# A change to a kernel

A Trainium2 kernel in raw Bass. Each change is traced through the code before it is run; then its result is given, and at the end why.

## The inputs

From the reference program:

~~~python
kernel_name = 'mk_cond_resid_d4_seqx_r4_b38c88'
~~~

The reference program's inputs, by name, type and shape:

~~~text
x: float32 [128, 64, 256]
cond_1024: float32 [128, 256]
itok_BxS_2_50255: int32 [128, 64]
L0_cond_W_z: float32 [256, 256]
L0_cond_U_z: float32 [256, 256]
L0_cond_C_z: float32 [256, 256]
L0_cond_b_z: float32 [256]
L0_cond_W_r: float32 [256, 256]
L0_cond_U_r: float32 [256, 256]
L0_cond_C_r: float32 [256, 256]
L0_cond_b_r: float32 [256]
L0_cond_W: float32 [256, 256]
L0_cond_U: float32 [256, 256]
L0_cond_C: float32 [256, 256]
L0_cond_b: float32 [256]
L1_cond_time_maa_k: float32 [256]
L1_cond_time_maa_r: float32 [256]
L1_cond_w_recept: float32 [256, 256]
L1_cond_w_key: float32 [16, 256, 512]
L1_cond_w_value: float32 [16, 512, 256]
L2_cond_W: float32 [256, 512]
L2_cond_b: float32 [256]
L2_cond_alpha: float32 [256]
L3_cond_Wx: float32 [256, 256]
L3_cond_Wh: float32 [256, 256]
L3_cond_b: float32 [256]
~~~

## The kernel

This version passes the check below. Parts that the changes do not touch are left out, as marked.

~~~python
import numpy as np
from contextlib import ExitStack
import concourse.bass as bass
import concourse.mybir as mybir
F32 = mybir.dt.float32
F32R = mybir.dt.float32r
I32 = mybir.dt.int32
ALU = mybir.AluOpType
ACT = mybir.ActivationFunctionType
AX = mybir.AxisListType
P = 128
B, T, D = 128, 64, 256
K = D // P
W = K * B
NP = T // 2
E, F = 16, 512
C = B * T // E
FT = F // P
ST = C // P
NSLOT = E * C
HASH = 5099 % E
NVEC = 8
V_BZ, V_BR, V_BH, V_MK, V_MR, V_B2, V_AL, V_B3 = range(NVEC)
C_R, C_Z, C_H = range(3)
U_R, U_Z, U_H, L2_H, L3_H = range(5)
S_R, S_Z, S_H, S_REC, S_L2, S_L3 = range(6)
HI, LO = 0, 1
AHEAD = 4
EARLY = 4
RA = 10
def wait_past(eng, sem, count):
    if not isinstance(count, int) or count > 0:
        eng.wait_ge(sem, count)
def exists(m, end=NP, start=0):
    return not isinstance(m, int) or start <= m < end
def build(nc, x, cond, ids, cmats, mats, smats, vecs, w_key, w_value, out, rows, yrows):
    with ExitStack() as ctx:
        scope = [ctx]
        def sb(name, shape, dt=F32):
            return scope[0].enter_context(nc.sbuf_tensor(name, shape, dt))
        def sem(name):
            return ctx.enter_context(nc.semaphore(name))
        bank = [ctx.enter_context(nc.psum_tensor(f"bank{i}", [P, 512], F32)) for i in range(8)]
        def pair_of(bk):
            return bk[:, :].rearrange("p (o s b) -> p o s b", o=K, s=2)
        xs = sb("xs", [P, (T + 1) * W])
        wm = sb("wm", [P, 5, K, D])
        wr = sb("wr", [P, 6, 2, K, D], F32R)
        vec = sb("vec", [P, NVEC, K])
# ... lines 50 to 53 left out
        dx2 = [sb("dx2", [P, 2 * W])]
# ... lines 55 to 75 left out
        wvr = sb("wvr", [P, 2, 2, FT, D], F32R)
        with ExitStack() as phase:
            scope[0] = phase
            wsrc = sb("wsrc", [P, 6, K, D])
# ... lines 80 to 88 left out
            row = sb("row", [P, 4, D])
        with ExitStack() as phase:
            scope[0] = phase
            einr = sb("einr", [P, 2, K, C], F32R)
# ... lines 93 to 96 left out
        phases.close()
        with ExitStack() as phase:
            scope[0] = phase
            dx2.append(sb("dx2_even", [P, 2 * W]))
            xr.append(sb("xr_even", [P, 2 * W]))
            xrs.append(sb("xrs_odd", [P, 2, 2, K, B], F32R))
            rr_on = sb("rr_on", [P, (NP - EARLY) * 2 * W])
            yrow = sb("yrow", [P, 4, D])
            x2s = sb("x2s", [P, 2, 2, K, B], F32R)
            x3s = sb("x3s", [P, 2, 2, K, B], F32R)
            h2 = sb("h2", [P, 2, W])
            h3 = sb("h3", [P, 4, W])
            leak_t = sb("leak_t", [P, W])
            g2 = sb("g2", [P, W])
            gz, pre, hl = sb("gz", [P, W]), sb("pre", [P, W]), sb("hl", [P, W])
        x0_in, x_in, c_in, id_in = sem("x0_in"), sem("x_in"), sem("c_in"), sem("id_in")
        cm_in = [sem(f"cm_in_{g}") for g in "rzh"]
        um_in, ws_in, wrest_in = sem("um_in"), sem("ws_in"), sem("wrest_in")
        zfill, zeros_set = sem("zfill"), sem("zeros_set")
        consts, const_step, warmed = sem("consts"), sem("const_step"), sem("warmed")
        leak_ready = sem("leak_ready")
        route_step = sem("route_step")
        total_ready, before_mm, slots_ready = sem("total_ready"), sem("before_mm"), sem("slots_ready")
        v_mm, v_ready = sem("v_mm"), sem("v_ready")
        ws_hi, ws_lo = sem("ws_hi"), sem("ws_lo")
        x_hi, x_lo = sem("x_hi"), sem("x_lo")
        h_ready = sem("h_ready")
# ... lines 124 to 134 left out
        einT_mm, ein_hi, ein_lo = sem("einT_mm"), sem("ein_hi"), sem("ein_lo")
        h_mm, rel_ready, sq_ready = sem("h_mm"), sem("rel_ready"), sem("sq_ready")
        hid_hi, hid_lo = sem("hid_hi"), sem("hid_lo")
        o_mm, o_ready = sem("o_mm"), sem("o_ready")
        y_out = [sem("y_out0"), sem("y_out1")]
        idy_ready = sem("idy_ready")
        gath = [sem(f"gath{i}") for i in range(4)]
        dx2_ready, xr_ready, xr_hi, xr_lo = sem("dx2_ready"), sem("xr_ready"), sem("xr_hi"), sem("xr_lo")
        rec_mm, rec_sig, yT_mm, ry_ready = sem("rec_mm"), sem("rec_sig"), sem("yT_mm"), sem("ry_ready")
        x2_ready, x2_hi, x2_lo = sem("x2_ready"), sem("x2_hi"), sem("x2_lo")
        x3_ready, x3_hi, x3_lo = sem("x3_ready"), sem("x3_hi"), sem("x3_lo")
        x2_used, x3_used = sem("x2_used"), sem("x3_used")
        h2_ready, h3_ready, hl_ready = sem("h2_ready"), sem("h3_ready"), sem("hl_ready")
        g_mm, g_sig, gz_ready, pre_ready = sem("g_mm"), sem("g_sig"), sem("gz_ready"), sem("pre_ready")
        p3_mm, out_ready, stored = sem("p3_mm"), sem("out_ready"), sem("stored")
        pool_paced = sem("pool_paced")
        FIRST = 4
        def loads_of(n):
            if isinstance(n, int) and n < FIRST:
                return 16
            return (n - (FIRST - 2)) * 16
        ZPARTS = 4
        ZR = NSLOT // ZPARTS
        def at(t):
            return bass.ds(t * W + W, W)
        def pair(n, before=0):
            return bass.ds(n * 2 * W + (1 - before) * W, 2 * W)
        def half(k):
            return slice(k * B, (k + 1) * B)
        def split_of(tile):
            return lambda c, k: tile[:, c, :, k, :]
        def parity(q):
            return (q + RA) % 2
        def rr_of(n):
            if isinstance(n, int) and n < EARLY:
                return rr[:, n, :]
            return rr_on[:, bass.ds((n - EARLY) * 2 * W, 2 * W)]
        def over_pairs(eng, pair_c):
            for n in range(-AHEAD, 4):
                pair_c(n, n % 2, n // 2, True)
            full = (NP - RA - 1) // 2
            with eng.Fori(2, full) as i:
                pair_c(2 * i, 0, i, True)
                pair_c(2 * i + 1, 1, i, True)
            for n in range(2 * full, 2 * full + 2):
                pair_c(n, n % 2, n // 2, True)
            with eng.Fori(full + 1, NP // 2 - 2) as i:
                pair_c(2 * i, 0, i, False)
                pair_c(2 * i + 1, 1, i, False)
            for n in range(NP - AHEAD, NP + 2):
                pair_c(n, n % 2, n // 2, True)
        block = ctx.enter_context(nc.Block())
        @block.sync
        def _(sp):
            sp.dma_start(xs[:, 0:W], cond).then_inc(c_in, 16)
            sp.dma_start(vec[:, :, :], vecs).then_inc(c_in, 16)
            sp.dma_start(xs[:, pair(0)], x[:, 0:2 * W]).then_inc(x0_in, 16)
            sp.dma_start(wsrc[:, 0:3, :, :], smats[:, 0:3, :, :]).then_inc(ws_in, 16)
            sp.dma_start(wm[:, U_R:U_H + 1, :, :], mats[:, U_R:U_H + 1, :, :]).then_inc(um_in, 16)
            sp.dma_start(xs[:, W + 2 * W:W + FIRST * 2 * W], x[:, 2 * W:FIRST * 2 * W]).then_inc(x_in, 16)
            sp.wait_ge(zeros_set, 1)
            for i in range(ZPARTS):
                sp.dma_start(rows[i * ZR:(i + 1) * ZR, :].rearrange("(p s) d -> p s d", p=P),
                             zeros[:, :].unsqueeze(1).broadcast_to([P, ZR // P, D])).then_inc(zfill, 16)
            sp.dma_start(yrows[NSLOT:NSLOT + 1, :], zeros[0:1, :]).then_inc(zfill, 16)
            with sp.Fori(FIRST, NP) as n:
                sp.wait_ge(x_in, loads_of(n) - 16)
                sp.dma_start(xs[:, pair(n)], x[:, bass.ds(n * 2 * W, 2 * W)]).then_inc(x_in, 16)
            sp.dma_start(wsrc[:, 3:6, :, :], smats[:, 3:6, :, :]).then_inc(wrest_in, 16)
            sp.dma_start(wm[:, L2_H:L3_H + 1, :, :], mats[:, L2_H:L3_H + 1, :, :]).then_inc(wrest_in, 16)
            def load_kv(e, u):
                sp.dma_start(wkv[:, u, 0, :], w_key[:, bass.ds(e * K * F, K * F)]).then_inc(kv_in[u], 16)
                sp.dma_start(wkv[:, u, 1, :], w_value[:, bass.ds(e * FT * D, FT * D)]).then_inc(kv_in[u], 16)
            def load_rows(e, u):
                sp.dma_start(ein[:, :, :],
                             rows[bass.ds(e * C, C), :].rearrange("(s p) d -> p s d", p=P)).then_inc(ein_in[u], 16)
            def store(e, u):
                sp.wait_ge(o_ready, (e + 1) * 2)
                sp.dma_start(yrows[bass.ds(e * C, C), :].rearrange("(s p) d -> p s d", p=P),
                             yo[:, u, :, :]).then_inc(y_out[u], 16)
            load_kv(0, 0)
            load_kv(1, 1)
            for u in range(4):
                sp.wait_ge(scat[u], 16 * (T // 4))
            load_rows(0, 0)
            sp.wait_ge(einT_mm, K)
            load_rows(1, 1)
            with sp.Fori(1, E // 2) as n:
                for u in range(2):
                    sp.wait_ge(w_lo, (2 * n + u - 1) * 2)
                    load_kv(2 * n + u, u)
                    sp.wait_ge(einT_mm, (2 * n + u) * K)
                    load_rows(2 * n + u, u)
                    store(2 * n + u - 2, u)
            for e in range(E - 2, E):
                store(e, e % 2)
            with sp.Fori(0, NP) as n:
                sp.wait_ge(out_ready, n + 1)
                sp.dma_start(out[:, bass.ds(n * 2 * W, 2 * W)], xs[:, pair(n)]).then_inc(stored, 16)
            sp.wait_ge(stored, 16 * NP)
        @block.tensor
        def _(pe):
            gates = [bank[0:2], bank[2:4], bank[4:6]]
            MISC, TR = bank[6], bank[7]
            def prod32(dst, w, rhs, start=False, ready=None):
                for k in range(K):
                    if ready:
                        pe.wait_ge(ready[0], ready[1] + k + 1)
                    for o in range(K):
                        mm = pe.matmul(dst(o), w[:, k, o * P:(o + 1) * P], rhs(k),
                                       start=start and o == 0 and k == 0, stop=k == K - 1, skip_group_check=True)
                return mm
            def receptance(n, p, bk, banks):
                pe.wait_ge(xr_lo, n + 1)
                wait_past(pe, rec_sig, n + 1 - banks)
                prod_split(bk, S_REC, split_of(xrs[p])).then_inc(rec_mm, 1)
            def prod_split(bk, m, rhs, first=0, last=6 * K):
                passes = [(o, k, a, b) for o in range(K) for k in range(K) for a, b in ((HI, HI), (HI, LO), (LO, HI))]
                for o, k, a, b in passes[first:last]:
                    mm = pe.matmul(pair_of(bk)[:, o, :, :], wr[:, m, a, k, o * P:(o + 1) * P], rhs(b, k),
                                   start=(o, k, a, b) == (0, 0, HI, HI), stop=False, skip_group_check=True)
                return mm
            def step_of(bk, s):
                return lambda o: pair_of(bk)[:, o, s, :]
            def keep_warm(count, w, bk=5):
                for _ in range(count):
                    pe.matmul(bank[bk][:, 0:P], w[:, 0:P], w[:, 0:P], start=True, stop=True)
# ... lines 262 to 264 left out
            for g, m in enumerate((C_R, C_Z, C_H)):
                pe.wait_ge(cm_in[m], 16)
                prod32(lambda o: gates[g][1][:, half(o)], wc[:, m, :, :], lambda k: xs[:, half(k)], True)\
                    .then_inc(v_mm, 1)
                if g == 0:
# ... lines 270 to 272 left out
            def turn_rows(t):
                pe.wait_ge(xk_ready, t + 1)
                wait_past(pe, row_ready, t)
                for k in range(K):
                    mm = pe.transpose(TR[:, k * P:(k + 1) * P], xk[:, half(k)], ident[:, :])
                mm.then_inc(tr_mm, 1)
# ... lines 279 to 321 left out
            TT, HB, OB = bank[0:2], bank[2:4], bank[4:8]
            def turn_in(e, u, n):
                pe.wait_ge(ein_in[u], (n + 1) * 16)
                wait_past(pe, ein_lo, e * K)
                for k in range(K):
                    for s in range(ST):
                        mm = pe.transpose(TT[k][:, s * P:(s + 1) * P], ein[:, s, k * P:(k + 1) * P], ident[:, :])
                    mm.then_inc(einT_mm, 1)
            def hidden(e, u):
                pe.wait_ge(w_lo, e * 2 + 1)
                for f in range(FT):
                    wait_past(pe, rel_ready, e * FT + f - 1)
                    for k in range(K):
                        if f == 0:
                            pe.wait_ge(ein_lo, e * K + k + 1)
                        for a, b in ((HI, HI), (HI, LO), (LO, HI)):
                            mm = pe.matmul(HB[f % 2][:, :], wkr[:, u, a, k, f * P:(f + 1) * P], einr[:, b, k, :],
                                           start=k == 0 and (a, b) == (HI, HI), stop=k == K - 1 and a == LO)
                    mm.then_inc(h_mm, 1)
            def project(e, u):
                pe.wait_ge(w_lo, (e + 1) * 2)
                wait_past(pe, o_ready, (e - 1) * 2)
                for f in range(FT):
                    pe.wait_ge(hid_lo, e * FT + f + 1)
                    for s in range(ST):
                        for a, b in ((HI, HI), (HI, LO), (LO, HI)):
                            mm = pe.matmul(OB[2 * u + s // 2][:, (s % 2) * D:(s % 2 + 1) * D],
                                           hidr[:, a, f, s * P:(s + 1) * P], wvr[:, u, b, f, :],
                                           start=f == 0 and s % 2 == 0 and (a, b) == (HI, HI),
                                           stop=f == FT - 1 and a == LO, skip_group_check=True)
                mm.then_inc(o_mm, 1)
            def experts(i, last=False):
                for u in range(2):
                    hidden(2 * i + u, u)
                    if not (last and u):
                        turn_in(2 * i + u + 1, 1 - u, i + u)
                    project(2 * i + u, u)
            for n in range(2, EARLY):
                receptance(n, 0, MISC, 1)
            turn_in(0, 0, 0)
            pe.wait_ge(rec_sig, EARLY)
            experts(0)
            with pe.Fori(1, E // 2 - 1) as i:
                experts(i)
            experts(E // 2 - 1, last=True)
            G, Q, REC, Y = bank[0:2], bank[2:4], bank[4:6], bank[6:8]
            def turn_y(n, q, s, count):
                if s == 0:
                    wait_past(pe, ry_ready, n - 1)
                pe.wait_ge(gath[2 * q + s], count * 16)
                for k in range(K):
                    mm = pe.transpose(Y[q][:, s * W + k * B:s * W + (k + 1) * B],
                                      yrow[:, 2 * q + s, k * P:(k + 1) * P], ident[:, :])
                mm.then_inc(yT_mm, 1)
            def proj2(n, q):
                pe.wait_ge(x2_lo, n + 1)
                prod_split(G[q], S_L2, split_of(x2s)).then_inc(x2_used, 1)
            def proj3(n, q):
                pe.wait_ge(x3_lo, n + 1)
                prod_split(Q[q], S_L3, split_of(x3s)).then_inc(x3_used, 1)
            def step3(t, q, s):
                pe.wait_ge(h3_ready, t + 1)
                prod32(step_of(Q[q], s), wm[:, L3_H, :, :], lambda k: h3[:, (2 * q + s - 1) % 4, half(k)])\
                    .then_inc(p3_mm, 1)
            def step2(t, q, s):
                prod32(step_of(G[q], s), wm[:, L2_H, :, :], lambda k: h2[:, 1 - s, half(k)],
                       ready=(h2_ready, 2 * t)).then_inc(g_mm, 1)
            def pair_c(n, q, i, ahead):
                if isinstance(n, int) and n in (-2, -1):
                    keep_warm(3, ident, 0)
                full = ahead and exists(n + RA)
                if exists(n):
                    step2(2 * n, q, 0)
                if exists(n + 1):
                    proj2(n + 1, 1 - q)
                if exists(n + 3):
                    turn_y(n + 3, 1 - q, 0, i + 2 + q)
                    if full:
                        turn_y(n + 3, 1 - q, 1, i + 2 + q)
                if exists(n - 2):
                    step3(2 * n - 3, q, 1)
                if exists(n):
                    step2(2 * n + 1, q, 1)
                if exists(n - 1):
                    proj3(n - 1, 1 - q)
                if exists(n + 3) and not full:
                    turn_y(n + 3, 1 - q, 1, i + 2 + q)
                if ahead and exists(n + RA, start=RA):
                    receptance(n + RA, parity(q), REC[parity(q)], 2)
                if exists(n - 1):
                    step3(2 * n - 2, 1 - q, 0)
# ... lines 413 to 418 left out
        def _(act):
            def own_wait():
                act.wait_ge(zeros_set, 1)
# ... lines 422 to 427 left out
            MISC, TR = bank[6], bank[7]
            def split_matrix(m):
                act.activation(wr[:, m, HI, :, :], wsrc[:, m, :, :], ACT.Copy).then_inc(ws_hi, 1)
            def split_x(n, q):
                own_wait()
                if isinstance(n, int) and n == 0:
                    act.wait_ge(x0_in, 16)
                else:
                    act.wait_ge(x_in, loads_of(n))
                wait_past(act, proj_mm[2], n - 1)
                act.activation(xsp[:, q, HI, :, :, :].rearrange("p s k b -> p (s k b)"),
                               xs[:, pair(n)], ACT.Copy).then_inc(x_hi, 1)
            def row_out(t, u, sent):
                act.wait_ge(tr_mm, t + 1)
                wait_past(act, scat[u], sent * 16)
                act.activation(row[:, u, :], TR[:, 0:D], ACT.Copy).then_inc(row_ready, 1)
            def high_key(e, u, n):
                act.wait_ge(kv_in[u], (n + 1) * 32)
                wait_past(act, h_mm, (e - 1) * FT)
                act.activation(wkr[:, u, HI, :, :].rearrange("p a b -> p (a b)"), wkv[:, u, 0, :], ACT.Copy)\
                   .then_inc(key_hi, 1)
            def high_xr(n, src, p, bufs):
                act.wait_ge(xr_ready, n + 1)
                wait_past(act, rec_mm, n + 1 - bufs)
                act.activation(xrs[p][:, HI, :, :, :].rearrange("p s k b -> p (s k b)"), xr[src][:, :], ACT.Copy)\
                   .then_inc(xr_hi, 1)
            def receptance(n, bk):
                own_wait()
                act.wait_ge(rec_mm, n + 1)
                act.activation(rr_of(n).rearrange("p (s k b) -> p k s b", s=2, k=K), pair_of(bk), ACT.Sigmoid)\
                   .then_inc(rec_sig, 1)
# ... lines 459 to 516 left out
            TT, HB, OB = bank[0:2], bank[2:4], bank[4:8]
            def split_in(e):
                for k in range(K):
                    act.wait_ge(einT_mm, e * K + k + 1)
                    if k == 0:
                        wait_past(act, h_mm, e * FT)
                    act.activation(einr[:, HI, k, :], TT[k][:, :], ACT.Copy).then_inc(ein_hi, 1)
            def high_sq(e, f):
                act.wait_ge(sq_ready, e * FT + f + 1)
                act.activation(hidr[:, HI, f, :], hsq[:, f % 2, :], ACT.Copy).then_inc(hid_hi, 1)
            def expert(e, u, sent, ahead, last=False):
                for f in range(FT):
                    act.wait_ge(h_mm, e * FT + f + 1)
# ... lines 530 to 550 left out
            expert(1, 1, 0, 1)
            with act.Fori(1, E // 2 - 1) as i:
                expert(2 * i, 0, i, i + 1)
                expert(2 * i + 1, 1, i, i + 1)
            expert(E - 2, 0, E // 2 - 1, None)
            expert(E - 1, 1, E // 2 - 1, None, last=True)
            G, Q, REC = bank[0:2], bank[2:4], bank[4:6]
            for n in range(EARLY, RA):
                receptance(n, REC[n % 2])
                if n + 2 < RA:
                    high_xr(n + 2, 1 - n % 2, n % 2, 2)
            def flat(t, c):
                return t[:, c, :, :, :].rearrange("p s k b -> p (s k b)")
            def high_x2(n):
                own_wait()
                act.wait_ge(x2_ready, n + 1)
                wait_past(act, x2_used, n)
                act.activation(flat(x2s, HI), xs[:, pair(n)], ACT.Copy).then_inc(x2_hi, 1)
            def high_x3(n):
                own_wait()
                act.wait_ge(x3_ready, 2 * n + 2)
                wait_past(act, x3_used, n)
                act.activation(flat(x3s, HI), xs[:, pair(n)], ACT.Copy).then_inc(x3_hi, 1)
            def gate2(t, q, s):
                act.wait_ge(g_mm, t + 1)
                for k in range(K):
                    act.activation(g2[:, half(k)], pair_of(G[q])[:, k, s, :], ACT.Sigmoid,
                                   bias=vec[:, V_B2, k:k + 1]).then_inc(g_sig, 1)
            def state2(t, s):
                for k in range(K):
                    act.wait_ge(pre_ready, 2 * t + k + 1)
                    act.activation(h2[:, s, half(k)], pre[:, half(k)], ACT.Tanh).then_inc(h2_ready, 1)
            def state3(t, q, s, n):
                wait_past(act, out_ready, n - 1)
                act.wait_ge(p3_mm, t + 1)
                for k in range(K):
                    a = act.activation(h3[:, 2 * q + s, half(k)], pair_of(Q[q])[:, k, s, :], ACT.Tanh,
                                       bias=vec[:, V_B3, k:k + 1])
                a.then_inc(h3_ready, 1)
            def pair_c(n, q, i, ahead):
                if exists(n - 1):
                    high_x3(n - 1)
                if exists(n):
                    gate2(2 * n, q, 0)
                if exists(n - 2):
                    state3(2 * n - 4, q, 0, n - 2)
                if exists(n):
                    state2(2 * n, 0)
                if ahead and exists(n + RA, start=RA):
                    high_xr(n + RA, 1 - parity(q), parity(q), 2)
                if exists(n - 2):
                    state3(2 * n - 3, q, 1, n - 2)
                if exists(n):
                    gate2(2 * n + 1, q, 1)
                if exists(n + 2):
                    high_x2(n + 2)
                if exists(n):
                    state2(2 * n + 1, 1)
                if ahead and exists(n + RA, start=RA):
                    receptance(n + RA, REC[parity(q)])
            over_pairs(act, pair_c)
        @block.vector
        def _(dve):
            gates = [bank[0:2], bank[2:4], bank[4:6]]
            MISC = bank[6]
# ... lines 616 to 618 left out
            def link(ins):
                chain[0] += 1
                ins.then_inc(route_step, 1)
                dve.wait_ge(route_step, chain[0])
            def route():
                dve.wait_ge(id_in, 16)
                link(dve.tensor_single_scalar(id_i[:, :], id_i[:, :], E - 1, ALU.bitwise_and))
                link(dve.tensor_single_scalar(id_i[:, :], id_i[:, :], float(HASH), ALU.mult))
                link(dve.tensor_single_scalar(id_i[:, :], id_i[:, :], E - 1, ALU.bitwise_and))
                link(dve.tensor_copy(ef[:, :], id_i[:, :]))
                dve.wait_ge(consts, 1)
                link(dve.tensor_tensor(onehot[:, :, :], eidx[:, :, :],
                                       ef[:, :].unsqueeze(1).broadcast_to([P, E, T]), ALU.is_equal))
                dve.wait_ge(consts, 2)
                link(dve.tensor_tensor_scan(count[:, :], carry[:, :], onehot[:, :, :].rearrange("p e t -> p (e t)"),
                                            0.0, ALU.mult, ALU.add))
                count3 = count[:, :].rearrange("p (e t) -> p e t", t=T)
                dve.tensor_copy(total[:, :], count3[:, :, T - 1:T].rearrange("p e t -> p (e t)"))\
# ... lines 637 to 655 left out
            def low(dst, src, high, done):
                dve.tensor_tensor(dst, src, high.bitcast(F32), ALU.subtract).then_inc(done, 1)
            def low_matrix(m):
                dve.wait_ge(ws_hi, m + 1)
                low(wr[:, m, LO, :, :], wsrc[:, m, :, :], wr[:, m, HI, :, :], ws_lo)
            def low_x(n, q):
                dve.wait_ge(x_hi, n + 1)
                f = [xsp[:, q, c, :, :, :].rearrange("p s k b -> p (s k b)") for c in (HI, LO)]
                low(f[LO], xs[:, pair(n)], f[HI], x_lo)
            route()
            low_x(0, 0)
# ... lines 667 to 669 left out
            def add_cond(g, n, q):
                if isinstance(n, int) and n == 0:
                    dve.wait_ge(v_ready, g + 1)
                dve.wait_ge(proj_mm[g], n + 1)
                bk = gates[g][q]
                dve.tensor_tensor(bk[:, :], bk[:, :], v2[:, g, :, :, :].rearrange("p k s b -> p (k s b)"),
                                  ALU.add).then_inc(cond_in[g], 1)
            for g in range(3):
                add_cond(g, 0, 0)
            low_x(1, 1)
            def mix(t, u):
                dve.wait_ge(dx_ready, t + 1)
                wait_past(dve, tr_mm, t)
                for k in range(K):
                    a = dve.scalar_tensor_tensor(xk[:, half(k)], dx[:, u, half(k)], vec[:, V_MK, k:k + 1],
                                                 xs[:, bass.ds(t * W + W + k * B, B)], ALU.mult, ALU.add)
                a.then_inc(xk_ready, 1)
            def low_first(j):
                part = [(wkr, wvr)[j][:, 0, c, :, :].rearrange("p a b -> p (a b)") for c in (HI, LO)]
                dve.wait_ge((key_hi, value_hi)[j], 1)
                low(part[LO], wkv[:, 0, j, :], part[HI], w_lo)
            def mix_r(n, p, bufs):
                dve.wait_ge(dx2_ready, n + 1)
                wait_past(dve, xr_lo, n + 1 - bufs)
                xr3, dx3 = (v[p][:, :].rearrange("p (s k b) -> p s k b", s=2, k=K) for v in (xr, dx2))
                x3 = xs[:, pair(n)].rearrange("p (s k b) -> p s k b", s=2, k=K)
                for k in range(K):
                    a = dve.scalar_tensor_tensor(xr3[:, :, k, :], dx3[:, :, k, :], vec[:, V_MR, k:k + 1],
                                                 x3[:, :, k, :], ALU.mult, ALU.add)
                a.then_inc(xr_ready, 1)
            def low_xr(n, src, p):
                dve.wait_ge(xr_hi, n + 1)
                f = [xrs[p][:, c, :, :, :].rearrange("p s k b -> p (s k b)") for c in (HI, LO)]
                low(f[LO], xr[src][:, :], f[HI], xr_lo)
            def spare(t):
                if t < 3:
                    place(t + 1)
                if T - 8 <= t < T - 5:
                    low_matrix(3 + t - (T - 8))
                if t == T - 5:
                    mix_r(0, 0, 1)
                if t == T - 4:
                    low_xr(0, 0, 0)
                if t == T - 3:
                    mix_r(1, 0, 1)
                if t == T - 2:
                    low_first(0)
                    low_xr(1, 0, 0)
            def pair_a(n, q):
                for s in range(2):
# ... lines 720 to 723 left out
                    for k in range(K):
                        dve.tensor_tensor(rg[:, k, :], rg[:, k, :], hp[:, half(k)], ALU.mult).then_inc(rh_ready, 1)
                    dve.wait_ge(z_sig, t + 1)
                    dve.scalar_tensor_tensor(wh[:, :], zg[:, :, :].rearrange("p k b -> p (k b)"), 1.0, hp,
                                             ALU.subtract, ALU.mult).then_inc(wh_ready, 1)
                    if exists(t - 1, end=T):
                        mix(t - 1, 1 - s)
                    dve.wait_ge(c_tanh, t + 1)
                    c = hh[:, :, :].rearrange("p k b -> p (k b)")
                    dve.tensor_tensor(c, zg[:, :, :].rearrange("p k b -> p (k b)"), c, ALU.mult).then_inc(ph_ready, 1)
                    dve.wait_ge(wh_ready, t + 1)
                    dve.wait_ge(ph_ready, t + 1)
                    wait_past(dve, x1_ready, t)
                    for k in range(K):
                        dve.tensor_tensor(hn[:, half(k)], hh[:, k, :], wh[:, half(k)], ALU.subtract)\
                           .then_inc(h_ready, 1)
                    if exists(n + 1):
# ... lines 741 to 757 left out
            dve.wait_ge(h_ready, 2 * t + 4)
            dve.tensor_tensor(xs[:, at(t)], xs[:, at(t)], h[:, 0, :], ALU.add).then_inc(x1_ready, 1)
            dve.wait_ge(x1_ready, t + 1)
            dve.wait_ge(xk_ready, t - 1)
            dve.tensor_tensor(dx[:, 1, :], xs[:, at(t - 1)], xs[:, at(t)], ALU.subtract).then_inc(dx_ready, 1)
            mix(t, 1)
            for n in range(2, EARLY):
                mix_r(n, 0, 1)
                low_xr(n, 0, 0)
                if n == 2:
                    low_first(1)
            mix_r(EARLY, 0, 1)
            TT = bank[0:2]
            def low_in(e):
                for k in range(K):
                    dve.wait_ge(ein_hi, e * K + k + 1)
                    low(einr[:, LO, k, :], TT[k][:, :], einr[:, HI, k, :], ein_lo)
            def low_sq(e, f):
                dve.wait_ge(hid_hi, e * FT + f + 1)
                low(hidr[:, LO, f, :], hsq[:, f % 2, :], hidr[:, HI, f, :], hid_lo)
            def expert(e, last=False):
                for f in range(FT):
# ... lines 780 to 782 left out
                    wait_past(dve, hid_lo, e * FT + f - 1)
                    dve.tensor_tensor(hsq[:, f % 2, :], hrel[:, f % 2, :], hrel[:, f % 2, :], ALU.mult)\
                       .then_inc(sq_ready, 1)
                    if f > 0:
                        low_sq(e, f - 1)
                low_sq(e, FT - 1)
                if not last:
                    low_in(e + 1)
            low_in(0)
            expert(0)
            low_xr(EARLY, 0, 0)
            mix_r(EARLY + 1, 0, 1)
            with dve.Fori(1, E - 1) as e:
                expert(e)
            expert(E - 1, last=True)
            Y = bank[6:8]
            dve.wait_ge(w_lo, 2 * E)
            for n in range(EARLY + 1, RA):
                mix_r(n + 1, (n + 1 + 1) % 2, 2)
                low_xr(n, (n + 1) % 2, n % 2)
            dve.wait_ge(y_out[0], 16 * (E // 2))
            dve.wait_ge(y_out[1], 16 * (E // 2))
            dve.tensor_scalar(leak_t[:, :].rearrange("p (k b) -> p k b", k=K),
                              vec[:, V_AL, :].unsqueeze(2).broadcast_to([P, K, B]), -1.0, 1.0,
                              ALU.mult, ALU.add).then_inc(leak_ready, 1)
            dve.tensor_copy(h2[:, 1, :], xs[:, 0:W]).then_inc(h2_ready, K)
            dve.tensor_copy(h3[:, 3, :], xs[:, 0:W]).then_inc(h3_ready, 1)
            def flat(t, c):
                return t[:, c, :, :, :].rearrange("p s k b -> p (s k b)")
            def gate_y(n, q):
                dve.wait_ge(yT_mm, 2 * n + 2)
                dve.wait_ge(rec_sig, n + 1)
                dve.tensor_tensor(rr_of(n), Y[q][:, :], rr_of(n), ALU.mult).then_inc(ry_ready, 1)
            def low_x2(n):
                dve.wait_ge(x2_hi, n + 1)
                low(flat(x2s, LO), xs[:, pair(n)], flat(x2s, HI), x2_lo)
            def low_x3(n):
                dve.wait_ge(x3_hi, n + 1)
                low(flat(x3s, LO), xs[:, pair(n)], flat(x3s, HI), x3_lo)
            def decay(t, s):
                dve.wait_ge(h2_ready, 2 * t + 2)
                dve.tensor_tensor(hl[:, :], h2[:, 1 - s, :], leak_t[:, :], ALU.mult).then_inc(hl_ready, 1)
            def inner(t):
                for k in range(K):
                    dve.wait_ge(g_sig, 2 * t + k + 1)
                    dve.tensor_tensor(gz[:, half(k)], g2[:, half(k)], xs[:, bass.ds(t * W + W + k * B, B)], ALU.mult)\
                       .then_inc(gz_ready, 1)
                dve.wait_ge(hl_ready, t + 1)
                for k in range(K):
                    dve.wait_ge(gz_ready, 2 * t + k + 1)
                    dve.tensor_tensor(pre[:, half(k)], gz[:, half(k)], hl[:, half(k)], ALU.add).then_inc(pre_ready, 1)
            def add_h2(t, s):
                dve.wait_ge(h2_ready, 2 * t + 4)
                dve.tensor_tensor(xs[:, at(t)], xs[:, at(t)], h2[:, s, :], ALU.add).then_inc(x3_ready, 1)
            def pair_c(n, q, i, ahead):
                if exists(n - 1):
                    low_x3(n - 1)
                if exists(n):
                    inner(2 * n)
                if exists(n + 2):
                    gate_y(n + 2, q)
                if isinstance(n, int) and n + 2 == 0:
                    dve.wait_ge(ry_ready, 1)
                    dve.tensor_tensor(xs[:, pair(0)], xs[:, pair(0)], rr_of(0), ALU.add).then_inc(x2_ready, 1)
                if exists(n):
                    add_h2(2 * n, 0)
                    decay(2 * n + 1, 1)
                if ahead and exists(n + RA, start=RA):
                    low_xr(n + RA, 1 - parity(q), parity(q))
                if ahead and exists(n + RA + 1, start=RA + 1):
                    mix_r(n + RA + 1, parity(q), 2)
                if exists(n):
                    inner(2 * n + 1)
                if exists(n + 2):
                    low_x2(n + 2)
                if exists(n):
                    add_h2(2 * n + 1, 1)
                if exists(n + 1):
                    decay(2 * n + 2, 0)
            over_pairs(dve, pair_c)
            n = NP - 1
            dve.wait_ge(h3_ready, T + 1)
            dve.wait_ge(out_ready, n)
            dve.tensor_tensor(xs[:, pair(n)], xs[:, pair(n)], h3[:, 2:4, :].rearrange("p s w -> p (s w)"),
                              ALU.add).then_inc(out_ready, 1)
        @block.gpsimd
        def _(pool):
            def own_wait():
                pool.wait_ge(zeros_set, 1)
            pool.iota(eidx[:, :, :], [[1, E], [0, T]], base=0, channel_multiplier=0,
                      allow_small_or_imprecise_dtypes=True).then_inc(consts, 1)
            pool.memset(carry[:, :], 1.0).then_inc(const_step, 1)
            pool.memset(lower[:, :], 1.0).then_inc(const_step, 1)
            pool.memset(ident[:, :], 0.0).then_inc(const_step, 1)
            pool.wait_ge(const_step, 3)
# ... lines 878 to 885 left out
            def step_a(t, u):
                pool.wait_ge(h_ready, 2 * t + 4)
                pool.sem_inc(pool_paced, 1)
                pool.tensor_tensor(xs[:, at(t)], xs[:, at(t)], h[:, 1 - u, :], ALU.add).then_inc(x1_ready, 1)
                pool.wait_ge(x1_ready, t + 1)
                wait_past(pool, xk_ready, t - 1)
                pool.sem_inc(pool_paced, 1)
                pool.tensor_tensor(dx[:, u, :], xs[:, at(t - 1)], xs[:, at(t)], ALU.subtract).then_inc(dx_ready, 1)
            def scatter(t, u, sent):
                wait_past(pool, scat[u], sent * 16)
                pool.tensor_copy(idx[:, u:u + 1], slot_i[:, bass.ds(t, 1)]).then_inc(idx_ready, 1)
                pool.wait_ge(idx_ready, t + 1)
                pool.wait_ge(row_ready, t + 1)
                pool.sem_inc(pool_paced, 1)
                pool.indirect_dma_start(rows, bass.IndirectOffsetOnAxis(idx[:, u:u + 1], axis=0), row[:, u, :], None,
                                        bounds_check=last_slot, oob_is_err=False).then_inc(scat[u], 16)
            def deltas(n, p, bufs):
                wait_past(pool, xr_ready, n + 1 - bufs)
                own_wait()
                pool.tensor_tensor(dx2[p][:, :], xs[:, pair(n, before=1)], xs[:, pair(n)], ALU.subtract)\
                    .then_inc(dx2_ready, 1)
            def pair_a(n, q, i):
                for s in range(2):
# ... lines 909 to 921 left out
                    if isinstance(t, int) and t == T - 4:
                        deltas(1, 0, 1)
                    if isinstance(t, int) and t == T - 2:
                        deltas(2, 0, 1)
            for n in range(4):
                pair_a(n, n % 2, n // 2)
            with pool.Fori(2, NP // 2 - 2) as i:
                pair_a(2 * i, 0, i)
                pair_a(2 * i + 1, 1, i)
            for n in range(NP - 4, NP):
                pair_a(n, n % 2, n // 2)
            scatter(T - 1, 3, T // 4 - 1)
            for n in range(3, EARLY + 2):
                deltas(n, 0, 1)
            def split_weights(e, u, n):
                pool.wait_ge(kv_in[u], (n + 1) * 32)
                wait_past(pool, o_mm, e - 1)
                key, value = ([wide[:, u, c, :, :].rearrange("p a b -> p (a b)") for c in (HI, LO)]
                              for wide in (wkr, wvr))
                pool.wait_ge(key_hi, e + 1)
                pool.tensor_tensor(key[LO], wkv[:, u, 0, :], key[HI].bitcast(F32), ALU.subtract).then_inc(w_lo, 1)
                pool.sem_inc(pool_paced, 1)
                pool.tensor_copy(value[HI], wkv[:, u, 1, :]).then_inc(value_hi, 1)
                pool.wait_ge(value_hi, e + 1)
                pool.tensor_tensor(value[LO], wkv[:, u, 1, :], value[HI].bitcast(F32), ALU.subtract).then_inc(w_lo, 1)
            pool.wait_ge(w_lo, 2)
            split_weights(1, 1, 0)
            with pool.Fori(1, E // 2) as i:
                split_weights(2 * i, 0, i)
                split_weights(2 * i + 1, 1, i)
            def gather(n, q, s, done):
                t, u = 2 * n + s, 2 * q + s
                wait_past(pool, gath[u], done * 16)
                wait_past(pool, yT_mm, t - 3)
                pool.tensor_copy(idx[:, u:u + 1], slot_i[:, bass.ds(t, 1)]).then_inc(idy_ready, 1)
                pool.wait_ge(idy_ready, t + 1)
                pool.sem_inc(pool_paced, 1)
                pool.indirect_dma_start(yrow[:, u, :], None, yrows, bass.IndirectOffsetOnAxis(idx[:, u:u + 1], axis=0),
                                        bounds_check=zero_row, oob_is_err=False).then_inc(gath[u], 16)
            def add_y(n, q):
                pool.wait_ge(ry_ready, n + 1)
                if exists(n + 1):
                    pool.wait_ge(dx2_ready, n + 2)
                pool.sem_inc(pool_paced, 1)
                pool.tensor_tensor(xs[:, pair(n)], xs[:, pair(n)], rr_of(n), ALU.add).then_inc(x2_ready, 1)
            def add_h3(n, q):
                pool.wait_ge(h3_ready, 2 * n + 3)
                pool.sem_inc(pool_paced, 1)
                pool.tensor_tensor(xs[:, pair(n)], xs[:, pair(n)],
                                   h3[:, 2 * q:2 * q + 2, :].rearrange("p s w -> p (s w)"), ALU.add)\
                    .then_inc(out_ready, 1)
            def pair_c(n, q, i, ahead):
                if ahead and exists(n + RA + 1, start=RA + 1):
                    deltas(n + RA + 1, parity(q), 2)
                if exists(n + 2, start=1):
                    add_y(n + 2, q)
                if exists(n + 4):
                    for s in range(2):
                        gather(n + 4, q, s, i + 2)
                if exists(n - 2, end=NP - 1):
                    add_h3(n - 2, q)
            pool.wait_ge(w_lo, 2 * E)
            for n in range(EARLY + 2, RA + 1):
                deltas(n, (n + 1) % 2, 2)
            pool.wait_ge(y_out[0], 16 * (E // 2))
            pool.wait_ge(y_out[1], 16 * (E // 2))
            over_pairs(pool, pair_c)
def _halves(a):
    return a.reshape(K, P, -1).transpose(1, 0, 2)
def kernel(x, cond_1024, itok_BxS_2_50255, L0_cond_W_z, L0_cond_U_z, L0_cond_C_z, L0_cond_b_z, L0_cond_W_r,
           L0_cond_U_r, L0_cond_C_r, L0_cond_b_r, L0_cond_W, L0_cond_U, L0_cond_C, L0_cond_b,
           L1_cond_time_maa_k, L1_cond_time_maa_r, L1_cond_w_recept, L1_cond_w_key, L1_cond_w_value,
           L2_cond_W, L2_cond_b, L2_cond_alpha, L3_cond_Wx, L3_cond_Wh, L3_cond_b):
    import concourse.bacc as bacc
    from concourse.bass_utils import run_bass_kernel_spmd
    a = np.asarray
# ... lines 998 to 1016 left out
    args = [nc.dram_tensor(n, v.shape, mybir.dt.from_np(v.dtype), kind="ExternalInput").ap() for n, v in laid.items()]
    out = nc.dram_tensor("out", (P, T * W), F32, kind="ExternalOutput").ap()
    rows = nc.dram_tensor("rows", (NSLOT, D), F32, kind="Internal").ap()
    yrows = nc.dram_tensor("yrows", (NSLOT + 1, D), F32, kind="Internal").ap()
# ... lines 1021 to 1025 left out
~~~

## The check

Each version is built for the chip and then run in the instruction-level simulator with its race detector on. The run must end, and the outputs must be finite and agree with the reference within bounds. A version can fail by a data race, a semaphore race, a deadlock, NaN or inf, wrong values, a read of memory that it has not written, or a refusal by the build. The simulator fills memory that was never written with NaN and refuses most reads of bytes that still belong to an earlier tile. The race detector takes semaphore waits and drains, with what follows from them, as order. Queue order serves between TensorE's matmuls and transposes, except in the row-tile case below; on another engine it does not order a compute instruction's write after an earlier compute instruction's read, whatever the distance. It also counts as data races, when nothing orders them, two engines on one PSUM bank and 32-partition quadrant, reads included; two matmuls from different row tiles of one tiling mode into one bank and quadrant; and two Pool instructions in which different Q7 cores both read or both write the same 16 partitions, the cores being counted from each operand's start partition. A wait on an engine's compute instruction covers its earlier compute instructions. Most reads of SBUF or PSUM bytes last written under another tensor's name are refused, padding included.

## Change 1, to the kernel above

~~~diff
--- before.py
+++ after.py
@@ -106,9 +106,9 @@
             x3s = sb("x3s", [P, 2, 2, K, B], F32R)
             h2 = sb("h2", [P, 2, W])
             h3 = sb("h3", [P, 4, W])
-            leak_t = sb("leak_t", [P, W])
+            leak = sb("leak", [P, K])
             g2 = sb("g2", [P, W])
-            gz, pre, hl = sb("gz", [P, W]), sb("pre", [P, W]), sb("hl", [P, W])
+            gz, pre = sb("gz", [P, W]), sb("pre", [P, W])
         x0_in, x_in, c_in, id_in = sem("x0_in"), sem("x_in"), sem("c_in"), sem("id_in")
         cm_in = [sem(f"cm_in_{g}") for g in "rzh"]
         um_in, ws_in, wrest_in = sem("um_in"), sem("ws_in"), sem("wrest_in")
@@ -144,9 +144,10 @@
         x2_ready, x2_hi, x2_lo = sem("x2_ready"), sem("x2_hi"), sem("x2_lo")
         x3_ready, x3_hi, x3_lo = sem("x3_ready"), sem("x3_hi"), sem("x3_lo")
         x2_used, x3_used = sem("x2_used"), sem("x3_used")
-        h2_ready, h3_ready, hl_ready = sem("h2_ready"), sem("h3_ready"), sem("hl_ready")
+        h2_ready, h3_ready = sem("h2_ready"), sem("h3_ready")
         g_mm, g_sig, gz_ready, pre_ready = sem("g_mm"), sem("g_sig"), sem("gz_ready"), sem("pre_ready")
-        p3_mm, out_ready, stored = sem("p3_mm"), sem("out_ready"), sem("stored")
+        p3_mm, out_ready, last_stored = sem("p3_mm"), sem("out_ready"), sem("last_stored")
+        stored, summed = [sem("stored0"), sem("stored1")], [sem("summed0"), sem("summed1")]
         pool_paced = sem("pool_paced")
         FIRST = 4
         def loads_of(n):
@@ -228,10 +229,23 @@
                     store(2 * n + u - 2, u)
             for e in range(E - 2, E):
                 store(e, e % 2)
-            with sp.Fori(0, NP) as n:
-                sp.wait_ge(out_ready, n + 1)
-                sp.dma_start(out[:, bass.ds(n * 2 * W, 2 * W)], xs[:, pair(n)]).then_inc(stored, 16)
-            sp.wait_ge(stored, 16 * NP)
+            def store_x3(n, q, i):
+                wait_past(sp, stored[q], i * 16)
+                sp.wait_ge(x3_ready, 2 * n + 2)
+                sp.dma_start(out[:, bass.ds(n * 2 * W, 2 * W)], xs[:, pair(n)]).then_inc(stored[q], 16)
+            store_x3(0, 0, 0)
+            store_x3(1, 1, 0)
+            with sp.Fori(1, NP // 2 - 1) as i:
+                store_x3(2 * i, 0, i)
+                store_x3(2 * i + 1, 1, i)
+            store_x3(NP - 2, 0, NP // 2 - 1)
+            sp.wait_ge(out_ready, 1)
+            sp.dma_start(out[:, (NP - 1) * 2 * W:NP * 2 * W], xs[:, pair(NP - 1)]).then_inc(last_stored, 16)
+            sp.wait_ge(summed[0], 16 * (NP // 2))
+            sp.wait_ge(summed[1], 16 * (NP // 2 - 1))
+            sp.wait_ge(stored[0], 16 * (NP // 2))
+            sp.wait_ge(stored[1], 16 * (NP // 2 - 1))
+            sp.wait_ge(last_stored, 16)
         @block.tensor
         def _(pe):
             gates = [bank[0:2], bank[2:4], bank[4:6]]
@@ -580,8 +594,8 @@
                 for k in range(K):
                     act.wait_ge(pre_ready, 2 * t + k + 1)
                     act.activation(h2[:, s, half(k)], pre[:, half(k)], ACT.Tanh).then_inc(h2_ready, 1)
-            def state3(t, q, s, n):
-                wait_past(act, out_ready, n - 1)
+            def state3(t, q, s, i):
+                wait_past(act, summed[q], i * 16)
                 act.wait_ge(p3_mm, t + 1)
                 for k in range(K):
                     a = act.activation(h3[:, 2 * q + s, half(k)], pair_of(Q[q])[:, k, s, :], ACT.Tanh,
@@ -593,13 +607,13 @@
                 if exists(n):
                     gate2(2 * n, q, 0)
                 if exists(n - 2):
-                    state3(2 * n - 4, q, 0, n - 2)
+                    state3(2 * n - 4, q, 0, i - 1)
                 if exists(n):
                     state2(2 * n, 0)
                 if ahead and exists(n + RA, start=RA):
                     high_xr(n + RA, 1 - parity(q), parity(q), 2)
                 if exists(n - 2):
-                    state3(2 * n - 3, q, 1, n - 2)
+                    state3(2 * n - 3, q, 1, i - 1)
                 if exists(n):
                     gate2(2 * n + 1, q, 1)
                 if exists(n + 2):
@@ -697,6 +711,9 @@
                     a = dve.scalar_tensor_tensor(xr3[:, :, k, :], dx3[:, :, k, :], vec[:, V_MR, k:k + 1],
                                                  x3[:, :, k, :], ALU.mult, ALU.add)
                 a.then_inc(xr_ready, 1)
+            def deltas(n, p):
+                dve.tensor_tensor(dx2[p][:, :], xs[:, pair(n, before=1)], xs[:, pair(n)], ALU.subtract)\
+                   .then_inc(dx2_ready, 1)
             def low_xr(n, src, p):
                 dve.wait_ge(xr_hi, n + 1)
                 f = [xrs[p][:, c, :, :, :].rearrange("p s k b -> p (s k b)") for c in (HI, LO)]
@@ -798,13 +815,12 @@
             Y = bank[6:8]
             dve.wait_ge(w_lo, 2 * E)
             for n in range(EARLY + 1, RA):
-                mix_r(n + 1, (n + 1 + 1) % 2, 2)
+                deltas(n + 1, n % 2)
                 low_xr(n, (n + 1) % 2, n % 2)
+                mix_r(n + 1, n % 2, 2)
             dve.wait_ge(y_out[0], 16 * (E // 2))
             dve.wait_ge(y_out[1], 16 * (E // 2))
-            dve.tensor_scalar(leak_t[:, :].rearrange("p (k b) -> p k b", k=K),
-                              vec[:, V_AL, :].unsqueeze(2).broadcast_to([P, K, B]), -1.0, 1.0,
-                              ALU.mult, ALU.add).then_inc(leak_ready, 1)
+            dve.tensor_scalar(leak[:, :], vec[:, V_AL, :], -1.0, 1.0, ALU.mult, ALU.add).then_inc(leak_ready, 1)
             dve.tensor_copy(h2[:, 1, :], xs[:, 0:W]).then_inc(h2_ready, K)
             dve.tensor_copy(h3[:, 3, :], xs[:, 0:W]).then_inc(h3_ready, 1)
             def flat(t, c):
@@ -819,50 +835,48 @@
             def low_x3(n):
                 dve.wait_ge(x3_hi, n + 1)
                 low(flat(x3s, LO), xs[:, pair(n)], flat(x3s, HI), x3_lo)
-            def decay(t, s):
-                dve.wait_ge(h2_ready, 2 * t + 2)
-                dve.tensor_tensor(hl[:, :], h2[:, 1 - s, :], leak_t[:, :], ALU.mult).then_inc(hl_ready, 1)
-            def inner(t):
+            def add_y(n):
+                dve.wait_ge(ry_ready, n + 1)
+                dve.tensor_tensor(xs[:, pair(n)], xs[:, pair(n)], rr_of(n), ALU.add).then_inc(x2_ready, 1)
+            def inner(t, s):
                 for k in range(K):
                     dve.wait_ge(g_sig, 2 * t + k + 1)
                     dve.tensor_tensor(gz[:, half(k)], g2[:, half(k)], xs[:, bass.ds(t * W + W + k * B, B)], ALU.mult)\
                        .then_inc(gz_ready, 1)
-                dve.wait_ge(hl_ready, t + 1)
+                dve.wait_ge(h2_ready, 2 * t + 2)
                 for k in range(K):
                     dve.wait_ge(gz_ready, 2 * t + k + 1)
-                    dve.tensor_tensor(pre[:, half(k)], gz[:, half(k)], hl[:, half(k)], ALU.add).then_inc(pre_ready, 1)
+                    dve.scalar_tensor_tensor(pre[:, half(k)], h2[:, 1 - s, half(k)], leak[:, k:k + 1], gz[:, half(k)],
+                                             ALU.mult, ALU.add).then_inc(pre_ready, 1)
             def add_h2(t, s):
                 dve.wait_ge(h2_ready, 2 * t + 4)
                 dve.tensor_tensor(xs[:, at(t)], xs[:, at(t)], h2[:, s, :], ALU.add).then_inc(x3_ready, 1)
             def pair_c(n, q, i, ahead):
+                if exists(n):
+                    inner(2 * n, 0)
                 if exists(n - 1):
                     low_x3(n - 1)
-                if exists(n):
-                    inner(2 * n)
                 if exists(n + 2):
                     gate_y(n + 2, q)
-                if isinstance(n, int) and n + 2 == 0:
-                    dve.wait_ge(ry_ready, 1)
-                    dve.tensor_tensor(xs[:, pair(0)], xs[:, pair(0)], rr_of(0), ALU.add).then_inc(x2_ready, 1)
+                if ahead and exists(n + RA + 1, start=RA + 1):
+                    deltas(n + RA + 1, parity(q))
+                if exists(n + 2):
+                    add_y(n + 2)
                 if exists(n):
                     add_h2(2 * n, 0)
-                    decay(2 * n + 1, 1)
+                if exists(n):
+                    inner(2 * n + 1, 1)
                 if ahead and exists(n + RA, start=RA):
                     low_xr(n + RA, 1 - parity(q), parity(q))
-                if ahead and exists(n + RA + 1, start=RA + 1):
-                    mix_r(n + RA + 1, parity(q), 2)
-                if exists(n):
-                    inner(2 * n + 1)
                 if exists(n + 2):
                     low_x2(n + 2)
                 if exists(n):
                     add_h2(2 * n + 1, 1)
-                if exists(n + 1):
-                    decay(2 * n + 2, 0)
+                if ahead and exists(n + RA + 1, start=RA + 1):
+                    mix_r(n + RA + 1, parity(q), 2)
             over_pairs(dve, pair_c)
             n = NP - 1
             dve.wait_ge(h3_ready, T + 1)
-            dve.wait_ge(out_ready, n)
             dve.tensor_tensor(xs[:, pair(n)], xs[:, pair(n)], h3[:, 2:4, :].rearrange("p s w -> p (s w)"),
                               ALU.add).then_inc(out_ready, 1)
         @block.gpsimd
@@ -958,31 +972,21 @@
                 pool.sem_inc(pool_paced, 1)
                 pool.indirect_dma_start(yrow[:, u, :], None, yrows, bass.IndirectOffsetOnAxis(idx[:, u:u + 1], axis=0),
                                         bounds_check=zero_row, oob_is_err=False).then_inc(gath[u], 16)
-            def add_y(n, q):
-                pool.wait_ge(ry_ready, n + 1)
-                if exists(n + 1):
-                    pool.wait_ge(dx2_ready, n + 2)
+            def add_h3(n, q, i):
+                pool.wait_ge(h3_ready, 2 * n + 3)
+                pool.wait_ge(stored[q], (i + 1) * 16)
+                wait_past(pool, summed[q], i * 16)
                 pool.sem_inc(pool_paced, 1)
-                pool.tensor_tensor(xs[:, pair(n)], xs[:, pair(n)], rr_of(n), ALU.add).then_inc(x2_ready, 1)
-            def add_h3(n, q):
-                pool.wait_ge(h3_ready, 2 * n + 3)
-                pool.sem_inc(pool_paced, 1)
-                pool.tensor_tensor(xs[:, pair(n)], xs[:, pair(n)],
-                                   h3[:, 2 * q:2 * q + 2, :].rearrange("p s w -> p (s w)"), ALU.add)\
-                    .then_inc(out_ready, 1)
+                pool.dma_start(out[:, bass.ds(n * 2 * W, 2 * W)],
+                               h3[:, 2 * q:2 * q + 2, :].rearrange("p s w -> p (s w)"),
+                               accum_op=ALU.add).then_inc(summed[q], 16)
             def pair_c(n, q, i, ahead):
-                if ahead and exists(n + RA + 1, start=RA + 1):
-                    deltas(n + RA + 1, parity(q), 2)
-                if exists(n + 2, start=1):
-                    add_y(n + 2, q)
                 if exists(n + 4):
                     for s in range(2):
                         gather(n + 4, q, s, i + 2)
                 if exists(n - 2, end=NP - 1):
-                    add_h3(n - 2, q)
+                    add_h3(n - 2, q, i - 1)
             pool.wait_ge(w_lo, 2 * E)
-            for n in range(EARLY + 2, RA + 1):
-                deltas(n, (n + 1) % 2, 2)
             pool.wait_ge(y_out[0], 16 * (E // 2))
             pool.wait_ge(y_out[1], 16 * (E // 2))
             over_pairs(pool, pair_c)
~~~

### Trace

1. Hunks in order.
- Buffers: `leak_t` and `hl` go; `leak` [P, K] arrives. `g2`, `gz`, `pre` move down.
- Semaphores: `hl_ready` and the single `stored` go; `last_stored`, `stored[2]`, `summed[2]` arrive.
- SP: the loop waiting on `out_ready` becomes `store_x3`, waiting on `x3_ready`, plus a last store and final waits.
- ACT: `state3` waits on `summed[q]` instead of `out_ready`.
- DVE: gains `deltas` and `add_y`; prelude reordered; `leak` computed; `decay` removed; `inner` uses `scalar_tensor_tensor`; `pair_c` reordered; the final `out_ready` wait dropped.
- Pool: loses `add_y` and deltas from 6 on; `add_h3` becomes an accumulating DMA into `out`.

2. `leak`. `dve.tensor_scalar(leak[:, :], vec[:, V_AL, :], ...)` writes all [P, 2]. The first reader is `inner(0, 0)` behind `h2_ready` >= 2. That value comes from the DVE copy `h2[:, 1, :]`, which follows the `tensor_scalar`; a wait on it covers earlier DVE work. `leak[:, k:k+1]` is a [P, 1] fp32 pointer scalar, which the Trainium skill allows on the Vector engine, and all inputs start at partition 0. The value is h2*leak + gz, as before.

3. `inner` counts. `h2_ready` is 2 after the copy and 2t+4 after `state2(t)`, so 2t+2 means `state2(t-1)` is done; `h2[:, 1 - s]` is that state. For t=0 it is slot 1, the copy; t=1 reads slot 0; t=63 reads slot 0.
Does writing `pre` for t race with `state2(t-1)` reading it? The same wait, 2t+2, closes it.
Does `gz` of t+1 overwrite a `gz` still being read by the t instruction on the same queue? `g_sig` 2t+3 needs `step2(t+1)`, which waits `h2_ready` 2t+4, so `state2(t)`, which waited `pre_ready` 2t+2. Ordered. The same chain protects `g2`.
`state2(t)` overwrites the t-2 slot: `pre_ready` of t follows DVE's completed reads in `inner(t-1)` and `add_h2(t-2)`, and `g_mm` t+1 follows PE's.

4. `deltas` on DVE, prelude. n=5: `deltas(6, 1)`, `low_xr(5, 0, 1)`, `mix_r(6, 1, 2)`. n=6: `deltas(7, 0)`. The last reader of `dx2[0]` is `mix_r(5, 0)` on the same queue, and the old `xr_ready` wait is gone. However `low_xr(5)` waited `xr_hi` 6, and `high_xr(5)` waited `xr_ready` 6 from `mix_r(5)`. Ordered. n=7: `deltas(8, 1)` follows `low_xr(6)`, which orders `mix_r(6)`. n=9 is alike.
In `pair_c`, n=0: `deltas(11, 0)` after `mix_r(9, 0)`, closed by `low_xr(9)`. n=1: `deltas(12, 1)` after `mix_r(10, 1)`, closed by `low_xr(10)` at n=0. Last: n=20 gives `deltas(31, 0)`; n=21 has none.

5. `dx2_ready` now has two incrementers. Pool supplies 0 to 5, count 6. DVE waited for 6 in `mix_r(5)` before `deltas(6)`, so the increments cannot swap.
`dx2[1]` lies in memory of a closed phase; the lines naming that memory are left out. The old writer, Pool, had `w_lo` 2E before this write; DVE has the same wait, and it brings Pool's earlier order with it. DVE's own `low_first` reads of `wkv` increment that semaphore themselves.

6. Prelude liveness. `low_xr(5)` now precedes `mix_r(6)`. `high_xr(5)` needs `xr_ready` 6, not 7; its call is left out, but the printed ACT loop starts at 6. `high_xr(6)` needs `mix_r(6)`, issued before `low_xr(6)`. `mix_r(7)` waits `xr_lo` 6, already issued. No cycle.

7. `add_y(n)` on DVE writes x1 into x2. Readers of x1: `mix_r(n)` is ordered through `xr_ready`, `xr_hi`, `xr_lo`, `rec_mm`, `rec_sig` n+1, which `gate_y` waits for. `deltas(n+1)` reads step 2n+1, and `mix_r(n+1)` waited `dx2_ready` n+2 earlier on DVE, since deltas run at least eight pairs ahead. The Pool writes of x1 were seen through `dx_ready` in `mix`; the last step's own DVE write was followed by `x1_ready` t+1. `rr_of(n)` is closed by `ry_ready` n+1. The x2 value read in `inner` follows `low_x2`, whose `x2_hi` comes after `x2_ready`.
`add_h2` over x2: `low_x2` leads through `x2_lo`, `proj2`, `g_mm`, `g_sig` and `h2_ready`. Ordered.

8. Liveness of the new `pair_c` order. `inner(2n)` needs `gate2(2n)`, after `high_x3(n-1)` on ACT, which needs `x3_ready` 2n from DVE's previous pair and `x3_used` n-1 from `proj3(n-2)` in PE pair n-1. That needs `low_x3(n-2)`, in DVE pair n-1. Good. Is `mix_r(n+11)` too late at the end? Its reader `high_xr(n+11)` sits in ACT pair n+1. `low_xr(n+10)` needs `high_xr(n+10)`, after `state2(2n)`, whose `inner(2n)` is already issued. `receptance(n+10)` is then free. `add_y(n+2)` needs `turn_y(n+2)` of PE pair n-1. No cycle.

9. `store_x3`. Loop i=1..14 stores pairs 2..29, then 30; pairs 0 and 1 precede. `stored[0]` ends at 256, `stored[1]` at 240, matching the final waits. Each issue first waits for the preceding store on its semaphore, so no partial counts mix. `x3_ready` 2n+2 means `add_h2(2n+1)` is done. Does anything later write those bytes of `xs`? Only pair 31's final DVE add does, and pair 31 is stored after `out_ready` 1. That add waits `h3_ready` 65, downstream of `x3_lo` 32 and `step3(63)`, so the split reads are finished.

10. Accumulating DMA. It is issued on gpsimd, which the Trainium skill names as the only queue that can accumulate; source is SBUF fp32, destination DRAM fp32, each element once. The skill warns that an accumulate must wait for earlier writers of its bytes: `stored[q]` (i+1)*16 does that. n=2 passes index 0: pair 0 waits `stored[0]` 16. n=19 (q=1, i=9) passes 8: pair 17 is the ninth odd store, 144. n=32 passes 15: pair 30 waits 256. `summed` totals are 256 and 240, as SP waits.
`h3`: the data wait 2n+3 is `state3(2n+1)`. Slot reuse in pair m with index j waits `summed[q]` j*16, so pair m-2's transfer has ended. Last: n=33 waits `summed[1]` 240, pairs 1..29. PE's old reads are behind `p3_mm`.
Liveness: ACT pair n waits for `add_h3(n-4)`, in Pool pair n-2, needing `state3` of ACT pair n-2 and a store released in DVE pair n-4. The gathers ahead of it need `turn_y` of PE pair n-3. Closed.

11. Moved memory. `g2`, `gz`, `pre` are first written after the y gathers and `step2(0)`, so after the `y_out` completions; each is written by half before that half is read. Space shrinks. No removed name remains in a printed line; a use in the left-out lines cannot be seen.

12. Nothing found fails. The riskiest new access is the accumulate into `out`, closed by `pool.wait_ge(stored[q], (i + 1) * 16)`; next is DVE rewriting `dx2[p]`, closed by `low_xr`'s `xr_hi` wait. What remains is whether the builder takes the accumulate with a loop-held address. The forecast is a pass.

Verdict before the run: it passes the check (chance of passing: 85 in 100).

### Result

The version passed the check. It also gave the right result on a Trainium2 chip.

## Why change 1 passed

A near version failed with a semaphore race:

~~~text
SemaphoreRace: Pool (I-6066) waits for semaphore $200 stored >= 16, which can be met by SP (I-207) (incremented it to 16) and also by SP (I-207) (incremented it to 32): on hardware the wait may pass after either.
~~~

From that version to this one (the hunks that bear on the fault; 4 others are left out):

~~~diff
--- before.py
+++ after.py
@@ -147,5 +147,6 @@
         h2_ready, h3_ready = sem("h2_ready"), sem("h3_ready")
         g_mm, g_sig, gz_ready, pre_ready = sem("g_mm"), sem("g_sig"), sem("gz_ready"), sem("pre_ready")
-        p3_mm, out_ready, stored, summed = sem("p3_mm"), sem("out_ready"), sem("stored"), sem("summed")
+        p3_mm, out_ready, last_stored = sem("p3_mm"), sem("out_ready"), sem("last_stored")
+        stored, summed = [sem("stored0"), sem("stored1")], [sem("summed0"), sem("summed1")]
         pool_paced = sem("pool_paced")
         FIRST = 4
@@ -229,11 +230,21 @@
             for e in range(E - 2, E):
                 store(e, e % 2)
-            with sp.Fori(0, NP - 1) as n:
+            def store_x3(n, q, i):
+                wait_past(sp, stored[q], i * 16)
                 sp.wait_ge(x3_ready, 2 * n + 2)
-                sp.dma_start(out[:, bass.ds(n * 2 * W, 2 * W)], xs[:, pair(n)]).then_inc(stored, 16)
+                sp.dma_start(out[:, bass.ds(n * 2 * W, 2 * W)], xs[:, pair(n)]).then_inc(stored[q], 16)
+            store_x3(0, 0, 0)
+            store_x3(1, 1, 0)
+            with sp.Fori(1, NP // 2 - 1) as i:
+                store_x3(2 * i, 0, i)
+                store_x3(2 * i + 1, 1, i)
+            store_x3(NP - 2, 0, NP // 2 - 1)
             sp.wait_ge(out_ready, 1)
-            sp.dma_start(out[:, (NP - 1) * 2 * W:NP * 2 * W], xs[:, pair(NP - 1)]).then_inc(stored, 16)
-            sp.wait_ge(summed, 16 * (NP - 1))
-            sp.wait_ge(stored, 16 * NP)
+            sp.dma_start(out[:, (NP - 1) * 2 * W:NP * 2 * W], xs[:, pair(NP - 1)]).then_inc(last_stored, 16)
+            sp.wait_ge(summed[0], 16 * (NP // 2))
+            sp.wait_ge(summed[1], 16 * (NP // 2 - 1))
+            sp.wait_ge(stored[0], 16 * (NP // 2))
+            sp.wait_ge(stored[1], 16 * (NP // 2 - 1))
+            sp.wait_ge(last_stored, 16)
         @block.tensor
         def _(pe):
@@ -962,11 +973,12 @@
                 pool.indirect_dma_start(yrow[:, u, :], None, yrows, bass.IndirectOffsetOnAxis(idx[:, u:u + 1], axis=0),
                                         bounds_check=zero_row, oob_is_err=False).then_inc(gath[u], 16)
-            def add_h3(n, q):
+            def add_h3(n, q, i):
                 pool.wait_ge(h3_ready, 2 * n + 3)
-                pool.wait_ge(stored, (n + 1) * 16)
+                pool.wait_ge(stored[q], (i + 1) * 16)
+                wait_past(pool, summed[q], i * 16)
                 pool.sem_inc(pool_paced, 1)
                 pool.dma_start(out[:, bass.ds(n * 2 * W, 2 * W)],
                                h3[:, 2 * q:2 * q + 2, :].rearrange("p s w -> p (s w)"),
-                               accum_op=ALU.add).then_inc(summed, 16)
+                               accum_op=ALU.add).then_inc(summed[q], 16)
             def pair_c(n, q, i, ahead):
                 if exists(n + 4):
~~~

The easiest place to break was the output path. Pool's accumulating DMA adds `h3` into `out` after SP has stored x3 there, so it must know that one particular store has landed. The near version kept one `stored` semaphore and let SP issue a store whenever `x3_ready` allowed, so two stores could be in flight on it. The message shows this: Pool's wait for 16 could be met while SP's I-207 raised the count to 16 or to 32.

The Trainium skill states the rule: DMAs finish engine by engine, two in flight sharing a semaphore can fill each other's count, and each in-flight slot needs its own.

Here `stored[q]` is split by pair parity, and `wait_past(sp, stored[q], i * 16)` holds SP until the previous store on that semaphore has ended. Pool's `pool.wait_ge(stored[q], (i + 1) * 16)` can then be met only by the store of its own pair. `wait_past(pool, summed[q], i * 16)` does the same for `summed[q]`, on which ACT's `state3` relies before rewriting an `h3` slot. The last store has `last_stored` to itself. The near run stopped at `stored`; whether its single `summed` would also have been reported was not run.

The trace in hindsight. The forecast was right. Steps 9 and 10 decided it: each store waits for its predecessor on the semaphore, and the accumulate waits for its own store; the totals 256 and 240 recount correctly. Step 7's "deltas run at least eight pairs ahead" recounts correctly: `add_y(n)` runs in DVE pair n-2, and `deltas(n+1)` and `mix_r(n+1)` run in pair n-10, eight pairs earlier, or before the loop. Steps 5 and 6 rested partly on left-out lines. The doubt in step 12, an accumulate at a loop-held address, is settled by the pass and the chip run.

To carry over. When a loop of DMAs increments one semaphore and another engine waits for a particular DMA's count, check that the issuer waits out the earlier DMA on that semaphore, or the other engine's wait for its count, before issuing the next, or that each in-flight slot has its own.
